# A change to a kernel

A Trainium2 kernel in raw Bass. Each change is traced through the code before it is run; then its result is given, and at the end why.

## The inputs

From the reference program:

~~~python
kernel_name = 'mk_conv_preact_d1_conv_nhwc256_5d8b51'
_drawn_inputs = setup_inputs
def setup_inputs(seed: int = 0):
    np.random.seed(seed)
    _w = jnp.asarray
    def _rec_inputs():
        import jax
        import jax.numpy as jnp
        _gk = jax.random.key(seed)
        x = -0.0003929 + 0.9999 * jax.random.normal(jax.random.fold_in(_gk, 1), (2, 128, 256, 256), jnp.float32)
        return x
    x = _rec_inputs()
    def _L0_conv_setup():
        import jax, jax.numpy as jnp
        import numpy as np
        NUM_HEADS = 4
        key = jax.random.key(seed)
        ks = jax.random.split(key, 5)
        B, T, F, C = (2, 128, 256, 256)
        s = 1.0 / np.sqrt(C)
        return {'x': jax.random.normal(ks[0], (B, T, F, C), jnp.float32), 'w_in': jax.random.normal(ks[1], (3 * C, C), jnp.float32) * s, 'b_in': jax.random.normal(ks[2], (3 * C,), jnp.float32) * 0.01, 'w_out': jax.random.normal(ks[3], (C, C), jnp.float32) * s, 'b_out': jax.random.normal(ks[4], (C,), jnp.float32) * 0.01, 'band': 16}
    _L0_conv_all = _L0_conv_setup()
    _L0_conv_in = {k: v for k, v in _L0_conv_all.items() if k in ('w_in', 'b_in', 'w_out', 'b_out', )}
    del _L0_conv_all
    return {
        "x": x,
        "L0_conv_w_in": _L0_conv_in["w_in"],
        "L0_conv_b_in": _L0_conv_in["b_in"],
        "L0_conv_w_out": _L0_conv_in["w_out"],
        "L0_conv_b_out": _L0_conv_in["b_out"],
    }
def setup_inputs(seed=0):
    import zlib
    import numpy as np
    out = dict(_drawn_inputs(seed))
    spreads = {}
    factors = {'L0_conv_b_in': 4.876, 'L0_conv_b_out': 6.043}
    for name, (base, spread) in spreads.items():
        noise = np.random.default_rng([zlib.crc32(name.encode()), seed]).standard_normal(out[name].shape)
        drawn = base * np.exp(spread * noise) if base else spread * noise
        out[name] = jnp.asarray(drawn.astype(out[name].dtype))
    for name, factor in factors.items():
        out[name] = (out[name] * factor).astype(out[name].dtype)
    return out
~~~

## The kernel

This version passes the check below.

~~~python
from contextlib import ExitStack
import numpy as np
import concourse.bass as bass
from concourse import mybir
from concourse.alu_op_type import AluOpType as ALU
F32 = mybir.dt.float32
F32R = mybir.dt.float32r
ACT = mybir.ActivationFunctionType
AX_X = mybir.AxisListType.X
P = 128
HEADS = 4
BAND = 16
GROUPS = 32
EPS = 1e-5
MASKED = -1e30
QB = 32
KB = 64
TOGETHER = 2
BODY = 2
STAT_RING = 4
CHUNK = 4
def block_order(ring):
    return [(q0, q0) for half in range(2) for q0 in range(QB * half, ring, KB)]
def constants(seq):
    ring = TOGETHER * seq
    mask = np.full((P, ring // QB, KB), MASKED, np.float32)
    for blk, (q0, k0) in enumerate(block_order(ring)):
        q = (q0 + np.arange(QB)) % ring
        k = (k0 - BAND + np.arange(KB)) % ring
        keep = (np.abs(q[:, None] - k[None, :]) <= BAND) & (q[:, None] // seq == k[None, :] // seq)
        mask[:, blk][np.tile(keep, (HEADS, 1))] = 0.0
    unit = np.eye(P, dtype=np.float32)
    size = 2 * P // GROUPS
    average = np.kron(np.eye(GROUPS, dtype=np.float32), np.full((size // 2, size // 2), 1.0 / size, np.float32))
    spread = np.kron(np.eye(GROUPS, dtype=np.float32), np.ones((1, size // 2), np.float32))
    return mask.reshape(P, -1), unit, average, spread
class Pair:
    def __init__(self, fixed, turn=None):
        self.fixed, self.turn = fixed, turn
    def __add__(self, n):
        return Pair(self.fixed + n, self.turn)
    def __sub__(self, n):
        return self + -n
    def over(self, n):
        if self.turn is None:
            return self.fixed // n
        return self.turn * (BODY // n) + self.fixed // n
    def slot(self, n):
        return self.fixed % n
    def counts(self, per_pair=1):
        return (self.over(1) + 1) * per_pair
def banded_attention(nc, x, w_in_t, w_out_t, b_in_c, b_out_r, mask_d, unit_d, average_d, spread_d, out):
    B, R, SEQ, C = x.shape
    D = C // HEADS
    KH = C // P
    RING = TOGETHER * SEQ
    TT = RING // P
    NB = RING // QB
    HB = NB // 2
    W3 = 3 * C
    ROWS = B * R
    PAIRS = ROWS // TOGETHER
    HALF = R // TOGETHER
    QSCALE = float(D) ** -0.5
    assert (B, HEADS * QB, KH, TT, D, KB, RING) == (2, P, 2, 4, 64, 2 * QB, 512) and 2 * BAND == QB
    HALO = BAND
    BLOCKS = block_order(RING)
    GS = C // GROUPS
    CT = CHUNK * SEQ // P
    CHUNKS = R // CHUNK
    HG = GROUPS // KH
    EARLY = 8
    LOOP0, LOOP0_END = EARLY, HALF - EARLY
    LOOP1, LOOP1_END = HALF, PAIRS - BODY
    SUMS = HALF - EARLY
    MEET, COLUMNS, SPREAD, SCALE = SUMS + 1, SUMS + 2, SUMS + 3, SUMS + 4
    assert CHUNKS == 2 * EARLY // BODY + (LOOP0_END - LOOP0) // BODY and CHUNK == TOGETHER * BODY
    assert EARLY % BODY == (LOOP1_END - LOOP1) % BODY == 0 and R % (CHUNK * STAT_RING) == 0 and SCALE + 1 < HALF
    x_blocks = x.rearrange("b r s c -> (b r s) c").rearrange("(m n i) (f j k) -> f i m n j k", n=NB, i=QB, k=KH, j=QB)
    x_pairs = x.rearrange("b (n r) (t p) c -> p (b n) (r t) c", p=P, r=TOGETHER)
    out_pairs = out.rearrange("b (n r) (t p) c -> p (b n) (r t) c", p=P, r=TOGETHER)
    flat = x.rearrange("b r s c -> (b r s) c")
    x_chunks = flat.rearrange("(n p j) c -> p n j c", p=P, j=CT)
    with ExitStack() as ctx:
        def sb(name, shape, dt=F32):
            return ctx.enter_context(nc.sbuf_tensor(name, shape, dt))
        def psum(name, shape):
            return ctx.enter_context(nc.psum_tensor(name, shape, F32))
        def sem(name):
            return ctx.enter_context(nc.semaphore(name))
        unit = sb("unit", [P, P])
        average = sb("average", [P, P])
        spread = sb("spread", [GROUPS, P])
        lanes_mean = sb("lanes_mean", [P, P])
        mask = sb("mask", [P, NB * KB])
        b_in = sb("b_in", [P, W3 // P])
        bq = sb("bq", [P, KH])
        b_out = sb("b_out", [P, C])
        w_in = sb("w_in", [P, KH, W3])
        w_out = sb("w_out", [P, KH, C])
        w_scaled = sb("w_scaled", [P, KH, W3])
        w_hi = [sb(f"w_hi{b}", [P, KH, W3], F32R) for b in range(B)]
        w_lo = [sb(f"w_lo{b}", [P, KH, W3], F32R) for b in range(B)]
        wo_hi = sb("wo_hi", [P, KH, C], F32R)
        wo_lo = sb("wo_lo", [P, KH, C], F32R)
        stat_x = sb("stat_x", [P, STAT_RING, CT, C])
        nat_dev = stat_x[:, 0, 0:2 * GROUPS * CHUNKS // C].rearrange("p j c -> p (j c)").rearrange(
            "p (g n e) -> p g n e", g=GROUPS, e=2)
        moments = sb("moments", [P, KH, R // 2, 6])
        nat_x = sb("nat_x", [P, KH, CT, P])
        nat_moments = sb("nat_moments", [P, GROUPS, CHUNKS, 2, 3])
        nat_sum = sb("nat_sum", [P, GROUPS])
        nat_mean = sb("nat_mean", [P, GROUPS])
        nat_square = sb("nat_square", [P, GROUPS])
        nat_cols = sb("nat_cols", [GROUPS, 2])
        stat = sb("stat", [P, KH, 2])
        neg_mean = [sb(f"neg_mean{b}", [P, 1]) for b in range(B)]
        rstd = sb("rstd", [P, 1])
        variance = sb("variance", [P, 1])
        newton = sb("newton", [P, 1])
        t1 = sb("t1", [P, KH])
        t2 = sb("t2", [P, KH])
        scrap = sb("scrap", [P, 1])
        xr = sb("xr", [P, 2, NB, QB, KH])
        x_turn = sb("x_turn", [P, KH, RING])
        res = sb("res", [P, 2, TT, C])
        xT = sb("xT", [P, 2, 2, KH, HALO + RING], F32R)
        q_sb = sb("q_sb", [P, KH, NB, QB])
        k_sb = sb("k_sb", [P, KH, RING])
        v_even = sb("v_even", [P, 2, TT, C])
        v_odd = sb("v_odd", [P, 2, TT, C])
        score = sb("score", [P, NB, KB])
        peak = sb("peak", [P, NB])
        prob = sb("prob", [P, NB * KB])
        probT = sb("probT", [P, 2, TT, HEADS, 2, QB])
        total = sb("total", [P, NB])
        oT = sb("oT", [P, 2, KH, RING], F32R)
        ring_bank = [psum(f"ring{i}", [P, RING]) for i in range(4)]
        ps_s = psum("ps_s", [P, 2, HB, KB])
        ps_o = psum("ps_o", [P, KH, RING])
        small = ps_s[:, 0].rearrange("p a b -> p (a b)")
        first_in = sem("first_in")
        w_in_here = sem("w_in_here")
        late_in = sem("late_in")
        stat_in = [sem(f"stat_in{i}") for i in range(STAT_RING)]
        stat_turned = sem("stat_turned")
        stat_taken = sem("stat_taken")
        nat_in = [sem(f"nat_in{i}") for i in range(KH)]
        nat_taken = sem("nat_taken")
        fin_dve = sem("fin_dve")
        fin_pe = sem("fin_pe")
        fin_act = sem("fin_act")
        table_back = sem("table_back")
        w_made = sem("w_made")
        zeros_set = sem("zeros_set")
        wo_high_made = sem("wo_high_made")
        wo_split = sem("wo_split")
        bq_made = sem("bq_made")
        pe_idle = sem("pe_idle")
        pool_idle = sem("pool_idle")
        x_in = [sem(f"x_in{i}") for i in range(2)]
        res_in = [sem(f"res_in{i}") for i in range(2)]
        x_turned = sem("x_turned")
        xhi_made = sem("xhi_made")
        xlo_made = sem("xlo_made")
        res_made = sem("res_made")
        qk_done = sem("qk_done")
        k_kept = sem("k_kept")
        q_kept = sem("q_kept")
        x_wrapped = sem("x_wrapped")
        v_done = sem("v_done")
        v_kept = sem("v_kept")
        v_moved = [sem(f"v_moved{i}") for i in range(2)]
        s_done = sem("s_done")
        s_masked = sem("s_masked")
        peak_found = sem("peak_found")
        s_shifted = sem("s_shifted")
        exp_done = sem("exp_done")
        total_made = sem("total_made")
        total_inverted = sem("total_inverted")
        p_made = sem("p_made")
        p_turned = sem("p_turned")
        p_kept = sem("p_kept")
        o_done = sem("o_done")
        ohi_made = sem("ohi_made")
        olo_made = sem("olo_made")
        y_done = sem("y_done")
        y_kept = sem("y_kept")
        y_out = [sem(f"y_out{i}") for i in range(2)]
        FIRST, LATE = 4, 3
        MEANS, VARIANCES, DEVIATIONS = (3, 24), (7, 25), (11, 29)
        SUMMED, CENTRED, COPIED = 16, 21, 23
        READ_MEAN, READ_COLUMNS, READ_CHANNELS = 17, 23, 25
        W_PARTS = [slice(0, C), slice(C, 2 * C), slice(2 * C, W3)]
        X_LOADS = P // QB
        Q_OPS = KH
        P_OPS = 4
        block = ctx.enter_context(nc.Block())
        def main(eng, step, loop0_end=LOOP0_END, loop1_end=LOOP1_END):
            for t in range(LOOP0):
                step(Pair(t), 0)
            with eng.Fori(0, (loop0_end - LOOP0) // BODY) as turn:
                for k in range(BODY):
                    step(Pair(LOOP0 + k, turn), 0)
            for t in range(loop0_end, HALF):
                step(Pair(t), 0)
            with eng.Fori(0, (loop1_end - LOOP1) // BODY) as turn:
                for k in range(BODY):
                    step(Pair(LOOP1 + k, turn), 1)
            for t in range(loop1_end, PAIRS):
                step(Pair(t), 1)
        def quarter(h, s):
            return h ^ s
        def at_step(t, n):
            return t.turn is None and t.fixed == n
        def stand_alone(eng, idle, pair):
            if pair.turn is not None:
                eng.sem_inc(idle, 1)
        def exists(pair):
            return pair.turn is not None or 0 <= pair.fixed < PAIRS
        def batch_of(pair, b):
            return pair.fixed // HALF if pair.turn is None else b
        def later(pair):
            return pair.turn is not None or pair.fixed >= 0
        def nat_units(t, b):
            if b == 1:
                return []
            if t.turn is None and t.fixed < EARLY:
                return [(t.fixed, 0), (t.fixed, 1)]
            if t.turn is not None or t.fixed < SUMS:
                return [(t.over(BODY) + EARLY // BODY, t.fixed % BODY)]
            return []
        @block.sync
        def _(sp):
            for dst, src in ((unit, unit_d), (average, average_d), (b_in, b_in_c), (spread, spread_d)):
                sp.dma_start(dst[:], src).then_inc(first_in, 16)
            def load_stat(place, turn_no, wait):
                if wait is not None:
                    sp.wait_ge(stat_turned, wait)
                sp.dma_start(stat_x[:, place:place + 1], x_chunks[:, bass.ds(turn_no, 1)]).then_inc(stat_in[place], 16)
            for n in range(STAT_RING):
                load_stat(n, n, None)
            with sp.Fori(0, CHUNKS // STAT_RING - 1) as turn:
                for n in range(STAT_RING):
                    load_stat(n, turn * STAT_RING + STAT_RING + n, turn * (4 * STAT_RING) + 4 * (n + 1))
            def load_x(pair):
                if later(pair - 2):
                    sp.wait_ge(x_turned, (pair - 2).counts())
                at = pair.slot(2)
                for f in range(P // QB):
                    sp.dma_start(xr[QB * f:QB * (f + 1), at:at + 1], x_blocks[f, :, bass.ds(pair.over(1), 1)]
                                 ).then_inc(x_in[at], 16)
            def load_res(pair):
                at = pair.slot(2)
                if later(pair - 2):
                    sp.wait_ge(y_out[at], pair.over(2) * 16)
                sp.dma_start(res[:, at:at + 1], x_pairs[:, bass.ds(pair.over(1), 1)]).then_inc(res_in[at], 16)
            def load_nat(chunk, k):
                sp.dma_start(nat_x[:, k:k + 1], x_chunks[:, bass.ds(chunk + CHUNKS, 1), :, P * k:P * (k + 1)]
                             ).then_inc(nat_in[k], 16)
            def next_nat(t, b):
                for chunk, k in nat_units(t, b):
                    if t.turn is not None or chunk + 1 < CHUNKS:
                        sp.wait_ge(nat_taken, chunk * KH + k + 1)
                        load_nat(chunk + 1, k)
            load_x(Pair(0))
            sp.dma_start(w_in[:], w_in_t.rearrange("(p k) n -> p k n", p=P)).then_inc(w_in_here, 16)
            for dst, src in ((mask[:], mask_d), (b_out[:], b_out_r),
                             (w_out[:], w_out_t.rearrange("(k p) n -> p k n", p=P))):
                sp.dma_start(dst, src).then_inc(late_in, 16)
            for n in range(1, 3):
                load_x(Pair(n))
            for k in range(KH):
                load_nat(0, k)
            def step(t, b):
                if exists(t + 3):
                    load_x(t + 3)
                load_res(t)
                if exists(t + 1):
                    move_v(t + 1)
                if later(t - 1):
                    store(t - 1)
                next_nat(t, b)
            def store(pair):
                sp.wait_ge(y_kept, pair.counts(2))
                at = pair.slot(2)
                sp.dma_start(out_pairs[:, bass.ds(pair.over(1), 1)], res[:, at:at + 1]).then_inc(y_out[at], 16)
            def move_v(pair):
                sp.wait_ge(v_kept, pair.counts(2))
                if later(pair - 2):
                    sp.wait_ge(o_done, (pair - 2).counts())
                h = pair.slot(2)
                sp.dma_start(v_odd[0:P - QB, h], v_even[QB:P, h]).then_inc(v_moved[h], 16)
                sp.dma_start(v_odd[P - QB:P, h, 0:TT - 1], v_even[0:QB, h, 1:TT]).then_inc(v_moved[h], 16)
                sp.dma_start(v_odd[P - QB:P, h, TT - 1], v_even[0:QB, h, 0]).then_inc(v_moved[h], 16)
            move_v(Pair(0))
            main(sp, step, LOOP0_END - BODY, LOOP1_END - BODY)
            store(Pair(PAIRS - 1))
            for at in range(2):
                sp.wait_ge(y_out[at], 16 * (PAIRS // 2))
        @block.tensor
        def _(pe):
            def mm(o, l, r, start=True, stop=True):
                return pe.matmul(o, l, r, start=start, stop=stop)
            pe.wait_ge(first_in, 16 * FIRST)
            def turn_chunk(n, before):
                for bank in range(4):
                    k, u = bank // 2, bank % 2
                    if before is not None:
                        pe.wait_ge(stat_taken, before - 4 + bank + 1)
                    for j in range(4):
                        last = pe.transpose(ring_bank[bank][:, P * j:P * (j + 1)],
                                            stat_x[:, n, 4 * u + j].rearrange("p (l k) -> p k l", k=KH)[:, k], unit[:])
                    last.then_inc(stat_turned, 1)
            for n in range(STAT_RING):
                pe.wait_ge(stat_in[n], 16)
                turn_chunk(n, 4 * n if n else None)
            with pe.Fori(0, CHUNKS // STAT_RING - 1) as turn:
                for n in range(STAT_RING):
                    pe.wait_ge(stat_in[n], turn * 16 + 32)
                    turn_chunk(n, turn * (4 * STAT_RING) + 4 * (STAT_RING + n))
            def average_groups():
                pe.wait_ge(fin_dve, 2)
                for k in range(KH):
                    last = mm(small[:, 0:2], average[:], stat[:, k], start=k == 0, stop=k == KH - 1)
                last.then_inc(fin_pe, 1)
                pe.wait_ge(fin_dve, 5)
                for k in range(KH):
                    last = mm(small[:, 8:9], average[:], t2[:, k:k + 1], start=k == 0, stop=k == KH - 1)
                last.then_inc(fin_pe, 1)
            def average_lanes(t):
                if at_step(t, MEET):
                    pe.wait_ge(s_masked, t.counts())
                    pe.wait_ge(fin_dve, SUMMED)
                    mm(small[:, 0:GROUPS], lanes_mean[:], nat_sum[:]).then_inc(fin_pe, 1)
                if at_step(t, COLUMNS):
                    pe.wait_ge(s_masked, t.counts())
                    pe.wait_ge(fin_dve, CENTRED)
                    mm(small[0:GROUPS, 0:1], nat_mean[:], lanes_mean[:, 0:1])
                    mm(small[0:GROUPS, 1:2], nat_square[:], lanes_mean[:, 0:1]).then_inc(fin_pe, 1)
                if at_step(t, SPREAD):
                    pe.wait_ge(s_masked, t.counts())
                    pe.wait_ge(fin_dve, COPIED)
                    mm(small[:, 8:10], spread[:], nat_cols[:]).then_inc(fin_pe, 1)
            def three(o, l_hi, l_lo, r_hi, r_lo, k):
                mm(o, l_hi, r_hi, start=k == 0, stop=False)
                mm(o, l_hi, r_lo, start=False, stop=False)
                return mm(o, l_lo, r_hi, start=False, stop=k == KH - 1)
            def weights_split(pair, b, n):
                if pair.turn is None and pair.fixed % HALF == 0:
                    pe.wait_ge(fin_dve, DEVIATIONS[b] + n)
            def project_q(pair, b):
                weights_split(pair, b, 1)
                pe.wait_ge(xlo_made, pair.counts())
                for m in range(KH):
                    if at_step(pair, 0):
                        pe.wait_ge(stat_taken, 4 * CHUNKS - 3 + m)
                    elif at_step(pair, 1):
                        pe.wait_ge(v_kept, m + 1)
                    elif at_step(pair, 2):
                        pe.wait_ge(v_kept, 2 + m + 1)
                    else:
                        pe.wait_ge(y_kept, (pair - 3).over(1) * 2 + m + 1)
                    turned_product(pair, b, ring_bank[m], m, slice(HALO, HALO + RING))
            def project_k(pair, b):
                weights_split(pair, b, 2)
                pe.wait_ge(x_wrapped, pair.counts())
                for m in range(KH):
                    if at_step(pair, 0):
                        pe.wait_ge(stat_taken, 4 * CHUNKS - 3 + 2 + m)
                    elif at_step(pair, 1):
                        pe.wait_ge(k_kept, m + 1)
                    else:
                        pe.wait_ge(p_kept, (pair - 2).over(1) * P_OPS + P_OPS // 2 * (m + 1))
                    turned_product(pair, b, ring_bank[2 + m], KH + m, slice(0, RING))
            def turned_product(pair, b, bank, m, tokens):
                h = pair.slot(2)
                cols = slice(P * m, P * (m + 1))
                for k in range(KH):
                    last = three(bank[:], w_hi[b][:, k, cols], w_lo[b][:, k, cols],
                                 xT[:, h, 0, k, tokens], xT[:, h, 1, k, tokens], k)
                last.then_inc(qk_done, 1)
            def project_v(pair, b):
                h = pair.slot(2)
                weights_split(pair, b, 3)
                for u in range(2):
                    pe.wait_ge(q_kept, pair.over(1) * KH + u + 1)
                    for n in range(2):
                        t = 2 * u + n
                        cols = slice(P * t, P * (t + 1))
                        for k in range(KH):
                            last = three(ring_bank[u][:, C * n:C * (n + 1)], xT[:, h, 0, k, cols], xT[:, h, 1, k, cols],
                                         w_hi[b][:, k, 2 * C:], w_lo[b][:, k, 2 * C:], k)
                    last.then_inc(v_done, 1)
            def window(ap, start, size):
                if start + size <= RING:
                    return ap[:, start:start + size]
                n = RING - start
                assert n * 2 == size
                return ap.rearrange("p (a b) -> p a b", b=n)[:, ::-(RING // n - 1)]
            def scores(pair):
                pe.wait_ge(q_kept, pair.counts(Q_OPS))
                pe.wait_ge(k_kept, pair.counts(KH))
                if later(pair - 1):
                    pe.wait_ge(s_masked, (pair - 1).counts())
                for n, count in ((MEET, READ_MEAN), (COLUMNS, READ_COLUMNS), (SPREAD, READ_CHANNELS)):
                    if at_step(pair, n + 1):
                        pe.wait_ge(fin_dve, count)
                stand_alone(pe, pe_idle, pair)
                for blk in [HB * (n % 2) + n // 2 for n in range(NB)]:
                    q0, k0 = BLOCKS[blk]
                    s, e = blk // HB, blk % HB
                    for h in range(HEADS):
                        lanes = slice(D * (h % 2), D * (h % 2 + 1))
                        at = QB * quarter(h, s)
                        last = mm(ps_s[at:at + QB, s, e], q_sb[lanes, h // 2, q0 // QB],
                                  window(k_sb[lanes, h // 2], k0, KB))
                last.then_inc(s_done, 1)
            def turn_p(pair):
                pe.wait_ge(p_made, pair.counts())
                for s in range(2):
                    if exists(pair + 1):
                        pe.wait_ge(k_kept, (pair + 1).over(1) * KH + s + 1)
                    else:
                        pe.wait_ge(p_kept, pair.over(1) * P_OPS)
                    for i in range(TT):
                        at = HB * KB * s + P * i
                        last = pe.transpose(ring_bank[2 + s][:, P * i:P * (i + 1)], prob[:, at:at + P], unit[:])
                    last.then_inc(p_turned, 1)
            def weigh_v(pair):
                half = pair.slot(2)
                pe.wait_ge(p_kept, pair.counts(P_OPS))
                pe.wait_ge(v_moved[half], (pair.over(2) + 1) * 48)
                if later(pair - 1):
                    pe.wait_ge(olo_made, (pair - 1).counts(KH))
                stand_alone(pe, pe_idle, pair)
                for s, v in enumerate((v_even, v_odd)):
                    for i in range(TT):
                        for h in range(HEADS):
                            o = ps_o[D * (h % 2):D * (h % 2 + 1), h // 2].rearrange(
                                "p (i c s q) -> p i c s q", c=2, s=2, q=QB)
                            last = mm(o[:, i, :, s],
                                      v[:, half, i, D * h:D * (h + 1)],
                                      probT[:, s, i, quarter(h, s)])
                last.then_inc(o_done, 1)
            def project_out(pair):
                if at_step(pair, 0):
                    pe.wait_ge(wo_split, KH)
                pe.wait_ge(olo_made, pair.counts(KH))
                for u in range(2):
                    if exists(pair + 2):
                        pe.wait_ge(v_kept, (pair + 2).over(1) * 2 + u + 1)
                    else:
                        pe.wait_ge(y_kept, (pair - 1).over(1) * 2 + u + 1)
                    for n in range(2):
                        t = 2 * u + n
                        cols = slice(P * t, P * (t + 1))
                        for k in range(KH):
                            last = three(ring_bank[u][:, C * n:C * (n + 1)], oT[:, 0, k, cols], oT[:, 1, k, cols],
                                         wo_hi[:, k], wo_lo[:, k], k)
                    last.then_inc(y_done, 1)
            average_groups()
            project_q(Pair(0), 0)
            project_k(Pair(0), 0)
            project_v(Pair(0), 0)
            def step(t, b):
                scores(t)
                if later(t - 1):
                    weigh_v(t - 1)
                if exists(t + 1):
                    project_q(t + 1, batch_of(t + 1, b))
                    project_k(t + 1, batch_of(t + 1, b))
                    project_v(t + 1, batch_of(t + 1, b))
                average_lanes(t)
                turn_p(t)
                if later(t - 1):
                    project_out(t - 1)
            main(pe, step)
            weigh_v(Pair(PAIRS - 1))
            project_out(Pair(PAIRS - 1))
        @block.scalar
        def _(act):
            def deviations(b):
                act.wait_ge(fin_dve, VARIANCES[b])
                act.activation(rstd[:], variance[:], ACT.Sqrt).then_inc(fin_act, 1)
            def bring_table():
                act.activation(scrap[:], b_in[:, 0:1], ACT.Exp).then_inc(table_back, 1)
            def split_w(b, n):
                act.wait_ge(w_made, 3 * b + n + 1)
                act.activation(w_hi[b][:, :, W_PARTS[n]], w_scaled[:, :, W_PARTS[n]], ACT.Identity).then_inc(fin_act, 1)
            def x_high(pair, b):
                if pair.turn is None and pair.fixed % HALF == 0:
                    act.wait_ge(fin_dve, MEANS[b])
                if later(pair - 2):
                    act.wait_ge(v_done, (pair - 2).counts(2))
                act.wait_ge(x_turned, pair.counts())
                act.activation(xT[:, pair.slot(2), 0, :, HALO:], x_turn[:], ACT.Identity,
                               bias=neg_mean[b][:, 0:1]).then_inc(xhi_made, 1)
            def keep_k(pair):
                if later(pair - 1):
                    act.wait_ge(s_done, (pair - 1).counts())
                for m in range(KH):
                    act.wait_ge(qk_done, pair.over(1) * 4 + KH + m + 1)
                    act.activation(k_sb[:, m], ring_bank[2 + m][:], ACT.Identity,
                                   bias=b_in[:, KH + m:KH + m + 1]).then_inc(k_kept, 1)
            def keep_q(pair):
                if later(pair - 1):
                    act.wait_ge(s_done, (pair - 1).counts())
                for m in range(KH):
                    act.wait_ge(qk_done, pair.over(1) * 4 + m + 1)
                    act.activation(q_sb[:, m], ring_bank[m][:].rearrange("p (a b) -> p a b", b=QB),
                                   ACT.Identity, bias=bq[:, m:m + 1], scale=QSCALE).then_inc(q_kept, 1)
            def keep_v(pair):
                half = pair.slot(2)
                if later(pair - 2):
                    act.wait_ge(o_done, (pair - 2).counts())
                    act.wait_ge(v_moved[half], pair.over(2) * 48)
                for u in range(2):
                    act.wait_ge(v_done, pair.over(1) * 2 + u + 1)
                    act.activation(v_even[:, half, 2 * u:2 * u + 2],
                                   ring_bank[u][:].rearrange("p (t c) -> p t c", c=C), ACT.Identity).then_inc(v_kept, 1)
            def exponent(pair):
                act.wait_ge(s_shifted, pair.counts())
                if later(pair - 1):
                    act.wait_ge(p_turned, (pair - 1).counts(2))
                act.activation(prob[:], score[:].rearrange("p a b -> p (a b)"), ACT.Exp).then_inc(exp_done, 1)
            def keep_p(pair):
                if later(pair - 1):
                    act.wait_ge(o_done, (pair - 1).counts())
                for s in range(2):
                    act.wait_ge(p_turned, pair.over(1) * 2 + s + 1)
                    for c in range(2):
                        lanes = slice(KB * c, KB * (c + 1))
                        act.activation(probT[lanes, s, :, :, c],
                                       ring_bank[2 + s][lanes].rearrange("p (i h q) -> p i h q", h=HEADS, q=QB),
                                       ACT.Identity).then_inc(p_kept, 1)
            def o_high(pair):
                act.wait_ge(o_done, pair.counts())
                if later(pair - 1):
                    act.wait_ge(y_done, (pair - 1).counts(2))
                for k in range(KH):
                    act.activation(oT[:, 0, k], ps_o[:, k], ACT.Identity,
                                   bias=b_in[:, 2 * KH + k:2 * KH + k + 1]).then_inc(ohi_made, 1)
            act.wait_ge(first_in, 16 * FIRST)
            act.wait_ge(zeros_set, 2)
            act.activation(bq[:], b_in[:, 0:KH], ACT.Identity, scale=QSCALE).then_inc(bq_made, 1)
            act.wait_ge(bq_made, 1)
            x_high(Pair(0), 0)
            deviations(0)
            split_w(0, 0)
            split_w(0, 1)
            split_w(0, 2)
            bring_table()
            keep_q(Pair(0))
            keep_k(Pair(0))
            act.wait_ge(late_in, 16 * LATE)
            for k in range(KH):
                act.activation(wo_hi[:, k], w_out[:, k], ACT.Identity).then_inc(wo_high_made, 1)
            keep_v(Pair(0))
            x_high(Pair(1), 0)
            def step(t, b):
                if later(t - 1):
                    o_high(t - 1)
                exponent(t)
                if exists(t + 1):
                    keep_q(t + 1)
                    keep_k(t + 1)
                    keep_v(t + 1)
                if at_step(t, SPREAD):
                    deviations(1)
                    bring_table()
                if exists(t + 2):
                    x_high(t + 2, batch_of(t + 2, b))
                keep_p(t)
                if at_step(t, SCALE):
                    for n in range(3):
                        split_w(1, n)
            main(act, step)
            o_high(Pair(PAIRS - 1))
        @block.gpsimd
        def _(pool):
            pool.memset(lanes_mean[:], 1.0 / P).then_inc(zeros_set, 1)
            pool.memset(probT[:], 0.0).then_inc(zeros_set, 1)
            pool.wait_ge(late_in, 16 * LATE)
            def residual(pair):
                at = pair.slot(2)
                pool.wait_ge(res_in[at], (pair.over(2) + 1) * 16)
                pool.wait_ge(p_made, pair.counts())
                pool.tensor_tensor(res[:, at], res[:, at], b_out[:].unsqueeze(1).broadcast_to([P, TT, C]),
                                   ALU.add).then_inc(res_made, 1)
            def wrap_x(pair):
                pool.wait_ge(xlo_made, pair.counts())
                stand_alone(pool, pool_idle, pair)
                h = pair.slot(2)
                pool.tensor_copy(xT[:, h, :, :, 0:HALO], xT[:, h, :, :, RING:RING + HALO]).then_inc(x_wrapped, 1)
            wrap_x(Pair(0))
            def step(t, b):
                if exists(t + 1):
                    wrap_x(t + 1)
                residual(t)
            main(pool, step)
        @block.vector
        def _(dve):
            def take_stats(bank, k, pair_no):
                return dve.bn_stats(moments[:, k, bass.ds(pair_no, 1)].rearrange("p a s -> p (a s)"), bank)
            def take_nats(t, b):
                for chunk, k in nat_units(t, b):
                    dve.wait_ge(nat_in[k], (chunk + 1) * 16)
                    for g in range(HG):
                        last = dve.bn_stats(nat_moments[:, HG * k + g, bass.ds(chunk, 1)]
                                            .rearrange("p a e s -> p (a e s)"), nat_x[:, k, :, GS * g:GS * (g + 1)])
                    last.then_inc(nat_taken, 1)
            def then(count, ins):
                ins.then_inc(fin_dve, 1)
                dve.wait_ge(fin_dve, count)
            def entries(tile):
                return tile.rearrange("p g n e -> p g (n e)")
            def gather(t):
                if at_step(t, SUMS):
                    dve.wait_ge(nat_taken, CHUNKS * KH)
                    dve.tensor_reduce(nat_square[:], entries(nat_moments[:, :, :, :, 2]), AX_X, ALU.add
                                      ).then_inc(fin_dve, 1)
                    dve.tensor_reduce(nat_sum[:], entries(nat_moments[:, :, :, :, 1]), AX_X, ALU.add
                                      ).then_inc(fin_dve, 1)
                if at_step(t, MEET):
                    dve.wait_ge(fin_pe, 3)
                    then(17, dve.tensor_scalar(nat_mean[:], small[:, 0:GROUPS], 0.5 / CHUNKS, None, ALU.mult))
                    wide = nat_mean[:].unsqueeze(2).broadcast_to([P, GROUPS, 2 * CHUNKS])
                    then(18, dve.tensor_tensor(entries(nat_dev), entries(nat_moments[:, :, :, :, 1]), wide,
                                               ALU.subtract))
                    then(19, dve.tensor_tensor(nat_dev, nat_dev, nat_dev, ALU.mult))
                    then(20, dve.tensor_reduce(nat_sum[:], entries(nat_dev), AX_X, ALU.add))
                    then(21, dve.scalar_tensor_tensor(out=nat_square[:], in0=nat_square[:], scalar=2.0 / (CT * GS),
                                                      in1=nat_sum[:], op0=ALU.mult, op1=ALU.add))
                if at_step(t, COLUMNS):
                    dve.wait_ge(fin_pe, 4)
                    then(22, dve.tensor_copy(nat_cols[:, 0:1], small[0:GROUPS, 0:1]))
                    then(23, dve.tensor_scalar(nat_cols[:, 1:2], small[0:GROUPS, 1:2], 0.5 / CHUNKS, None, ALU.mult))
                if at_step(t, SPREAD):
                    dve.wait_ge(fin_pe, 5)
                    then(24, dve.tensor_scalar(neg_mean[1][:], small[:, 8:9], -1.0, None, ALU.mult))
                    then(25, dve.tensor_scalar(variance[:], small[:, 9:10], EPS, None, ALU.add))
                    invert(1)
                if at_step(t, SCALE):
                    for n in range(3):
                        scale_w(1, n)
                if at_step(t, SCALE + 1):
                    for n in range(3):
                        low_w(1, n)
            def finish_turned():
                dve.wait_ge(stat_taken, 4 * CHUNKS)
                for k in range(KH):
                    then(1 + k, dve.bn_aggr(stat[:, k], moments[:, k].rearrange("p a s -> p (a s)")))
                dve.wait_ge(fin_pe, 1)
                then(3, dve.tensor_scalar(neg_mean[0][:], small[:, 0:1], -1.0, None, ALU.mult))
                then(4, dve.tensor_scalar(t1[:], stat[:, :, 0], neg_mean[0][:, 0:1], None, ALU.add))
                then(5, dve.tensor_tensor(t2[:], t1[:], t1[:], ALU.mult))
                dve.wait_ge(fin_pe, 2)
                then(6, dve.tensor_scalar(variance[:], small[:, 1:2], EPS, None, ALU.add))
                then(7, dve.tensor_tensor(variance[:], small[:, 8:9], variance[:], ALU.add))
            def invert(b):
                n = VARIANCES[b]
                dve.wait_ge(fin_act, 4 * b + 1)
                then(n + 1, dve.reciprocal(rstd[:], rstd[:]))
                then(n + 2, dve.scalar_tensor_tensor(out=newton[:], in0=rstd[:], scalar=-0.5, in1=rstd[:],
                                                     op0=ALU.mult, op1=ALU.mult))
                then(n + 3, dve.tensor_tensor(newton[:], newton[:], variance[:], ALU.mult))
                then(n + 4, dve.scalar_tensor_tensor(out=rstd[:], in0=newton[:], scalar=1.5, in1=rstd[:],
                                                     op0=ALU.add, op1=ALU.mult))
            def scale_w(b, n):
                dve.tensor_scalar(w_scaled[:, :, W_PARTS[n]], w_in[:, :, W_PARTS[n]],
                                  rstd[:, 0:1], None, ALU.mult).then_inc(w_made, 1)
            def low_w(b, n):
                dve.wait_ge(fin_act, 4 * b + n + 2)
                part = W_PARTS[n]
                dve.tensor_tensor(w_lo[b][:, :, part], w_scaled[:, :, part], w_hi[b][:, :, part].bitcast(F32),
                                  ALU.subtract).then_inc(fin_dve, 1)
            def x_low(pair, b):
                dve.wait_ge(xhi_made, pair.counts())
                dve.scalar_tensor_tensor(out=xT[:, pair.slot(2), 1, :, HALO:], in0=x_turn[:],
                                         scalar=neg_mean[b][:, 0:1],
                                         in1=xT[:, pair.slot(2), 0, :, HALO:].bitcast(F32),
                                         op0=ALU.add, op1=ALU.subtract).then_inc(xlo_made, 1)
            def turn_x(pair):
                dve.wait_ge(x_in[pair.slot(2)], (pair.over(2) + 1) * X_LOADS * 16)
                if later(pair - 1):
                    dve.wait_ge(xlo_made, (pair - 1).counts())
                dve.transpose(x_turn[:].rearrange("p k (n i) -> p k n i", i=QB),
                              xr[:, pair.slot(2)].rearrange("p n j k -> p k n j")).then_inc(x_turned, 1)
            def mask_scores(pair):
                dve.wait_ge(s_done, pair.counts())
                if later(pair - 1):
                    dve.wait_ge(exp_done, (pair - 1).counts())
                dve.tensor_tensor(score[:], ps_s[:].rearrange("p s a b -> p (s a) b"),
                                  mask[:].rearrange("p (a b) -> p a b", b=KB), ALU.add).then_inc(s_masked, 1)
            def find_peaks(pair):
                dve.wait_ge(s_masked, pair.counts())
                dve.tensor_reduce(peak[:], score[:], AX_X, ALU.max).then_inc(peak_found, 1)
            def shift_scores(pair):
                dve.wait_ge(peak_found, pair.counts())
                dve.tensor_tensor(score[:], score[:], peak[:].unsqueeze(2).broadcast_to([P, NB, KB]),
                                  ALU.subtract).then_inc(s_shifted, 1)
            def o_low(pair):
                for k in range(KH):
                    dve.wait_ge(ohi_made, pair.over(1) * KH + k + 1)
                    dve.scalar_tensor_tensor(out=oT[:, 1, k], in0=ps_o[:, k],
                                             scalar=b_in[:, 2 * KH + k:2 * KH + k + 1],
                                             in1=oT[:, 0, k].bitcast(F32),
                                             op0=ALU.add, op1=ALU.subtract).then_inc(olo_made, 1)
            def keep_y(pair):
                dve.wait_ge(res_made, pair.counts())
                at = pair.slot(2)
                for u in range(2):
                    dve.wait_ge(y_done, pair.over(1) * 2 + u + 1)
                    y = res[:, at, 2 * u:2 * u + 2].rearrange("p t c -> p (t c)")
                    dve.tensor_tensor(y, ring_bank[u][:], y, ALU.add).then_inc(y_kept, 1)
            def sum_exps(pair):
                dve.wait_ge(exp_done, pair.counts())
                dve.tensor_reduce(total[:], prob[:].rearrange("p (a b) -> p a b", b=KB), AX_X,
                                  ALU.add).then_inc(total_made, 1)
                dve.wait_ge(total_made, pair.counts())
                dve.reciprocal(total[:], total[:]).then_inc(total_inverted, 1)
            def divide_exps(pair):
                dve.wait_ge(total_inverted, pair.counts())
                p = prob[:].rearrange("p (a b) -> p a b", b=KB)
                dve.tensor_tensor(p, p, total[:].unsqueeze(2).broadcast_to([P, NB, KB]),
                                  ALU.mult).then_inc(p_made, 1)
            with dve.Fori(0, CHUNKS // STAT_RING) as turn:
                for n in range(STAT_RING):
                    for bank in range(4):
                        k, u = bank // 2, bank % 2
                        dve.wait_ge(stat_turned, turn * (4 * STAT_RING) + 4 * n + bank + 1)
                        take_stats(ring_bank[bank][:], k, turn * (2 * STAT_RING) + 2 * n + u).then_inc(stat_taken, 1)
            finish_turned()
            turn_x(Pair(0))
            x_low(Pair(0), 0)
            invert(0)
            dve.wait_ge(w_in_here, 16)
            scale_w(0, 0)
            scale_w(0, 1)
            low_w(0, 0)
            scale_w(0, 2)
            low_w(0, 1)
            low_w(0, 2)
            dve.wait_ge(late_in, 16 * LATE)
            for k in range(KH):
                dve.wait_ge(wo_high_made, k + 1)
                dve.tensor_tensor(wo_lo[:, k], w_out[:, k], wo_hi[:, k].bitcast(F32),
                                  ALU.subtract).then_inc(wo_split, 1)
            turn_x(Pair(1))
            x_low(Pair(1), 0)
            def step(t, b):
                mask_scores(t)
                find_peaks(t)
                shift_scores(t)
                if later(t - 1):
                    o_low(t - 1)
                sum_exps(t)
                divide_exps(t)
                if exists(t + 2):
                    turn_x(t + 2)
                take_nats(t, b)
                gather(t)
                if exists(t + 2):
                    x_low(t + 2, batch_of(t + 2, b))
                if later(t - 1):
                    keep_y(t - 1)
            main(dve, step)
            o_low(Pair(PAIRS - 1))
            keep_y(Pair(PAIRS - 1))
def kernel(**inputs):
    import concourse.bacc as bacc
    from concourse.bass_utils import run_bass_kernel_spmd
    x = np.ascontiguousarray(inputs["x"])
    b_in, b_out = np.asarray(inputs["L0_conv_b_in"]), np.asarray(inputs["L0_conv_b_out"])
    mask, unit, average, spread = constants(x.shape[2])
    arrays = {
        "x": x,
        "w_in_t": np.ascontiguousarray(np.asarray(inputs["L0_conv_w_in"]).T),
        "w_out_t": np.ascontiguousarray(np.asarray(inputs["L0_conv_w_out"]).T),
        "b_in_c": np.ascontiguousarray(b_in.reshape(-1, P).T),
        "b_out_r": np.ascontiguousarray(np.broadcast_to(b_out, (P, b_out.size))),
        "mask": mask, "unit": unit, "average": average, "spread": spread,
    }
    nc = bacc.Bacc("TRN2", target_bir_lowering=False, num_devices=1)
    args = [nc.dram_tensor(f"in_{n}", a.shape, mybir.dt.from_np(a.dtype), kind="ExternalInput").ap()
            for n, a in arrays.items()]
    out = nc.dram_tensor("out", x.shape, F32, kind="ExternalOutput").ap()
    banded_attention(nc, *args, out)
    r = run_bass_kernel_spmd(nc, [{f"in_{n}": a for n, a in arrays.items()}], core_ids=[0])
    return r.results[0]["out"]
~~~

## The check

Each version is built for the chip and then run in the instruction-level simulator with its race detector on. The run must end, and the outputs must be finite and agree with the reference within bounds. A version can fail by a data race, a semaphore race, a deadlock, NaN or inf, wrong values, a read of memory that it has not written, or a refusal by the build. The simulator fills memory that was never written with NaN and refuses most reads of bytes that still belong to an earlier tile.

## Change 1, to the kernel above

~~~diff
--- before.py
+++ after.py
@@ -132,12 +132,12 @@
         score = sb("score", [P, NB, KB])
         peak = sb("peak", [P, NB])
         prob = sb("prob", [P, NB * KB])
-        probT = sb("probT", [P, 2, TT, HEADS, 2, QB])
+        probT = sb("probT", [P, 2, TT, HEADS, QB])
         total = sb("total", [P, NB])
         oT = sb("oT", [P, 2, KH, RING], F32R)
         ring_bank = [psum(f"ring{i}", [P, RING]) for i in range(4)]
         ps_s = psum("ps_s", [P, 2, HB, KB])
-        ps_o = psum("ps_o", [P, KH, RING])
+        ps_o = psum("ps_o", [P, 2, KH, RING // 2])
         small = ps_s[:, 0].rearrange("p a b -> p (a b)")
         first_in = sem("first_in")
         w_in_here = sem("w_in_here")
@@ -156,6 +156,8 @@
         wo_high_made = sem("wo_high_made")
         wo_split = sem("wo_split")
         bq_made = sem("bq_made")
+        bias_carried = sem("bias_carried")
+        bias_added = sem("bias_added")
         pe_idle = sem("pe_idle")
         pool_idle = sem("pool_idle")
         x_in = [sem(f"x_in{i}") for i in range(2)]
@@ -194,7 +196,7 @@
         W_PARTS = [slice(0, C), slice(C, 2 * C), slice(2 * C, W3)]
         X_LOADS = P // QB
         Q_OPS = KH
-        P_OPS = 4
+        P_OPS = 2
         block = ctx.enter_context(nc.Block())
         def main(eng, step, loop0_end=LOOP0_END, loop1_end=LOOP1_END):
             for t in range(LOOP0):
@@ -211,6 +213,8 @@
                 step(Pair(t), 1)
         def quarter(h, s):
             return h ^ s
+        def key_half(rows, c):
+            return rows.rearrange("p k (i c q) -> p c (k i) q", c=2, q=KB)[:, c]
         def at_step(t, n):
             return t.turn is None and t.fixed == n
         def stand_alone(eng, idle, pair):
@@ -328,6 +332,13 @@
                 for k in range(KH):
                     last = mm(small[:, 8:9], average[:], t2[:, k:k + 1], start=k == 0, stop=k == KH - 1)
                 last.then_inc(fin_pe, 1)
+            def carry_bias():
+                pe.wait_ge(late_in, 16 * LATE)
+                for k in range(KH):
+                    last = mm(ps_o[:, 0].rearrange("p k t -> p (k t)")[:, 0:C],
+                              b_in[:, 2 * KH + k:2 * KH + k + 1].broadcast_to([P, P]), w_out[:, k],
+                              start=k == 0, stop=k == KH - 1)
+                last.then_inc(bias_carried, 1)
             def average_lanes(t):
                 if at_step(t, MEET):
                     pe.wait_ge(s_masked, t.counts())
@@ -431,17 +442,18 @@
                 half = pair.slot(2)
                 pe.wait_ge(p_kept, pair.counts(P_OPS))
                 pe.wait_ge(v_moved[half], (pair.over(2) + 1) * 48)
+                if at_step(pair, 0):
+                    pe.wait_ge(bias_added, 1)
                 if later(pair - 1):
                     pe.wait_ge(olo_made, (pair - 1).counts(KH))
                 stand_alone(pe, pe_idle, pair)
                 for s, v in enumerate((v_even, v_odd)):
                     for i in range(TT):
-                        for h in range(HEADS):
-                            o = ps_o[D * (h % 2):D * (h % 2 + 1), h // 2].rearrange(
-                                "p (i c s q) -> p i c s q", c=2, s=2, q=QB)
-                            last = mm(o[:, i, :, s],
-                                      v[:, half, i, D * h:D * (h + 1)],
-                                      probT[:, s, i, quarter(h, s)])
+                        for h, c in [(2 * k + e ^ c, c) for k in range(KH) for e in range(2) for c in range(2)]:
+                            keys = slice(KB * c, KB * (c + 1))
+                            at = KB * i + QB * s
+                            last = mm(ps_o[D * (h % 2):D * (h % 2 + 1), c, h // 2, at:at + QB],
+                                      v[keys, half, i, D * h:D * (h + 1)], probT[keys, s, i, quarter(h, s)])
                 last.then_inc(o_done, 1)
             def project_out(pair):
                 if at_step(pair, 0):
@@ -460,6 +472,7 @@
                                          wo_hi[:, k], wo_lo[:, k], k)
                     last.then_inc(y_done, 1)
             average_groups()
+            carry_bias()
             project_q(Pair(0), 0)
             project_k(Pair(0), 0)
             project_v(Pair(0), 0)
@@ -529,20 +542,17 @@
                     act.wait_ge(o_done, (pair - 1).counts())
                 for s in range(2):
                     act.wait_ge(p_turned, pair.over(1) * 2 + s + 1)
-                    for c in range(2):
-                        lanes = slice(KB * c, KB * (c + 1))
-                        act.activation(probT[lanes, s, :, :, c],
-                                       ring_bank[2 + s][lanes].rearrange("p (i h q) -> p i h q", h=HEADS, q=QB),
-                                       ACT.Identity).then_inc(p_kept, 1)
+                    act.activation(probT[:, s], ring_bank[2 + s][:].rearrange("p (i h q) -> p i h q", h=HEADS, q=QB),
+                                   ACT.Identity).then_inc(p_kept, 1)
             def o_high(pair):
                 act.wait_ge(o_done, pair.counts())
                 if later(pair - 1):
                     act.wait_ge(y_done, (pair - 1).counts(2))
-                for k in range(KH):
-                    act.activation(oT[:, 0, k], ps_o[:, k], ACT.Identity,
-                                   bias=b_in[:, 2 * KH + k:2 * KH + k + 1]).then_inc(ohi_made, 1)
+                for c in range(2):
+                    act.activation(key_half(oT[:, 0], c), ps_o[:, c].rearrange("p k (i q) -> p (k i) q", q=KB),
+                                   ACT.Identity).then_inc(ohi_made, 1)
             act.wait_ge(first_in, 16 * FIRST)
-            act.wait_ge(zeros_set, 2)
+            act.wait_ge(zeros_set, 1)
             act.activation(bq[:], b_in[:, 0:KH], ACT.Identity, scale=QSCALE).then_inc(bq_made, 1)
             act.wait_ge(bq_made, 1)
             x_high(Pair(0), 0)
@@ -580,8 +590,7 @@
         @block.gpsimd
         def _(pool):
             pool.memset(lanes_mean[:], 1.0 / P).then_inc(zeros_set, 1)
-            pool.memset(probT[:], 0.0).then_inc(zeros_set, 1)
-            pool.wait_ge(late_in, 16 * LATE)
+            pool.wait_ge(bias_added, 1)
             def residual(pair):
                 at = pair.slot(2)
                 pool.wait_ge(res_in[at], (pair.over(2) + 1) * 16)
@@ -701,12 +710,10 @@
                 dve.tensor_tensor(score[:], score[:], peak[:].unsqueeze(2).broadcast_to([P, NB, KB]),
                                   ALU.subtract).then_inc(s_shifted, 1)
             def o_low(pair):
-                for k in range(KH):
-                    dve.wait_ge(ohi_made, pair.over(1) * KH + k + 1)
-                    dve.scalar_tensor_tensor(out=oT[:, 1, k], in0=ps_o[:, k],
-                                             scalar=b_in[:, 2 * KH + k:2 * KH + k + 1],
-                                             in1=oT[:, 0, k].bitcast(F32),
-                                             op0=ALU.add, op1=ALU.subtract).then_inc(olo_made, 1)
+                for c in range(2):
+                    dve.wait_ge(ohi_made, pair.over(1) * 2 + c + 1)
+                    dve.tensor_tensor(key_half(oT[:, 1], c), ps_o[:, c].rearrange("p k (i q) -> p (k i) q", q=KB),
+                                      key_half(oT[:, 0], c).bitcast(F32), ALU.subtract).then_inc(olo_made, 1)
             def keep_y(pair):
                 dve.wait_ge(res_made, pair.counts())
                 at = pair.slot(2)
@@ -743,6 +750,9 @@
             low_w(0, 1)
             low_w(0, 2)
             dve.wait_ge(late_in, 16 * LATE)
+            dve.wait_ge(bias_carried, 1)
+            dve.tensor_tensor(b_out[:], ps_o[:, 0].rearrange("p k t -> p (k t)")[:, 0:C], b_out[:],
+                              ALU.add).then_inc(bias_added, 1)
             for k in range(KH):
                 dve.wait_ge(wo_high_made, k + 1)
                 dve.tensor_tensor(wo_lo[:, k], w_out[:, k], wo_hi[:, k].bitcast(F32),
~~~

### Trace

**Step 1. The hunks in order.**
- `probT` loses its 2-wide axis: [P, 2, TT, HEADS, QB]. `ps_o` becomes [P, 2, KH, RING // 2].
- New semaphores are `bias_carried` and `bias_added`. `P_OPS` goes from 4 to 2.
- New `key_half` views `oT` by 64-token halves.
- PE: new `carry_bias` writes `ps_o[:, 0]`. `weigh_v` gains a wait and splits the contraction into 64-row halves.
- ACT: `keep_p` is one op per `s`. `o_high` goes by `c`, without a bias. The `zeros_set` wait drops to 1.
- Pool: the `probT` memset goes, and the wait on `late_in` becomes a wait on `bias_added`.
- DVE: `o_low` goes by `c` as a `tensor_tensor`. A new add updates `b_out` from `ps_o`.

**Step 2. Bank layout of `ps_o`.** One `c` holds 2 × 256 fp32 = 2048 bytes, exactly one bank, so c=0 and c=1 are the two banks. The total stays 4 + 2 + 2 = 8. `carry_bias` writes columns 0..255 of bank c=0, 1 KiB, inside one bank. SBUF shrinks.

**Step 3. Do the 64-row matmuls cover the right outputs?** `2 * k + e ^ c` parses as `(2k+e)^c`. For k=0 the sequence (h,c) is (0,0), (1,1), (1,0), (0,1); for k=1 it is (2,0), (3,1), (3,0), (2,1). Every head meets every `c` once. Per pair there are 2 × 4 × 8 = 64 products, each with `start=True` and its own 32 columns on its own 64 partitions, so nothing accumulates and a cleared bit harms nothing. Columns `64*i + 32*s` for i=3, s=1 are 224..255, the last quarter of 256. No gap is left for a later read.

**Step 4. Are keys paired with the right probabilities?** Block e = 2i + c of half s has q0 = 32s + 128i + 64c. The transpose of `prob[:, at:at+P]` puts that block's 64 keys on partitions 64c..64c+63. `v_even` at i holds halo-shifted tokens 128i + p, so rows 64c onward match for s=0. `v_odd` is shifted by 32 rows and matches s=1. The old form reached the same sum through zeros in the other half, and those zeros are no longer read. `quarter(h, s)` still selects the transposed lane group.

**Step 5. Row tiles in a bank.** Keys 0..63 and 64..127 form different row tiles, and the Trainium skill's PSUM page says that different row tiles must not write one bank at once. Here row tile c writes only bank c, for all h. The operands both start at partition 64c and the output at 64·(h%2), which are allowed tile positions.

**Step 6. Readback.** `key_half(oT[:, 0], c)` has k stride 512 and i stride 128 with count 4, so (k i) merges to 8 rows of 64. The `ps_o[:, c]` view is also [P, 8, 64], with row 4k+i. Token 128i + 64c + q receives column 64i + q: with i=1, c=1, s=1, q=0, the token is 224 and the column is 96, which is 64 + 32. This matches q0 = 32 + 128 + 64 = 224. Values agree in order.

**Step 7. `o_high` and `o_low` ordering.** ACT takes bank 0, then bank 1. DVE waits for `pair.over(1) * 2 + c + 1`: 1 and 2 for pair 0, 15 and 16 for pair 7. DVE reads bank c only after ACT has finished it, so ACT on bank 1 beside DVE on bank 0 is no collision. DVE's read of half 0 of `oT[:, 0]` beside ACT's write of half 1 interleaves in address, yet shares no byte. The passing code already has such unordered interleaving, with `wrap_x` writing halos while `project_q` reads beyond them. `olo_made` still rises by 2, so `counts(KH)` in `weigh_v` and `project_out` means both halves. DVE takes one PSUM operand and one SBUF operand, which is legal.

**Step 8. `P_OPS` arithmetic.** `keep_p` now gives 2 increments per pair. `project_k` waits for `(pair-2).over(1)*2 + m + 1`: at pair 2 that is 1 and 2, the reads of `ring_bank[2]` and `[3]` for pair 0. At pair 10 it is 17 and 18, again pair 8's two ops. In the last `turn_p` (pair 127) it is 254, all ops through pair 126. `weigh_v(0)` waits for 2, and the final one for 256. Each bank is guarded by its own reader. The WAR on `probT` remains closed by `o_done`.

**Step 9. Bias algebra.** Each probability row is divided by its total before use, so the v bias passes through as itself. `carry_bias` forms the sum over k and partition of b_in × w_out. Column 2·KH+k holds channels 128k+p of v, `w_out` is laid out `(k p)`, and `oT` partition D·(h%2)+d at h//2 is channel 128k+p too. The broadcast [P, P] gives that row on all 128 output partitions, the layout `b_out` has. The start flag is set only for k=0 and nothing else uses that bank between. The zero-step stationary read is fp32, and the Trainium skill does not say anything against a repeated source element.

**Step 10. Who orders `b_out` and the first use of `ps_o`?** PE waits for `late_in` 48 before reading `w_out`, having waited on `first_in` for `b_in`. DVE waits for `late_in` and `bias_carried`, then adds in place. Pool reads `b_out` only past `bias_added`. `weigh_v(Pair(0))` runs in the unrolled step 1, so `at_step(pair, 0)` fires and PE overwrites bank 0 only after DVE's read completes. Both waits see one increment from one source.

**Step 11. Can the new waits close a cycle?** `wrap_x(0)` now needs `bias_added`, and PE's `project_k(0)` needs `x_wrapped`. Before its add, DVE needs `fin_pe` 2, `x_in`, `w_in_here`, ACT's three splits, `late_in` and `bias_carried`. ACT issues the splits before `keep_q(Pair(0))`, so they do not need the projections. PE issues `carry_bias` right after `average_groups`, before any projection. SP issues the late loads before `load_x(Pair(2))`, the first such load to wait on `x_turned`. DVE's wait on `wo_high_made`, which follows ACT's `keep_k(0)`, comes after the add. The chain is acyclic.

**Step 12. Removed waits.** `zeros_set` now receives one increment, and ACT waits for 1. `lanes_mean` is still ordered before PE's use at MEET, through ACT's later work. All 128 partitions of `probT[:, s]` are written by `keep_p` before any read, so its missing memset leaves no NaN.

**Step 13. Weighing.** No fault was found. The riskiest new access is the use of `ps_o` bank 0 for the bias product before the loop; `pe.wait_ge(bias_added, 1)` in `weigh_v` closes it. Remaining doubt concerns the zero-step stationary operand. The forecast is a pass.

Verdict before the run: it passes the check (chance of passing: 87 in 100).

### Result

The version passed the check.

## Why change 1 passed

A near version failed with a data race:

~~~text
PsumBankConflict: PSUM bank conflict (core 0): DVE READ(ps_o) and the earlier Activation READ(ps_o) both use PSUM bank 6, partitions 0-31, and nothing orders them: the earlier instruction is Activation instruction #28 and engine DVE is only synchronized with Activation instructions through #27.
Prior Instruction I-6125 : ACT Activation out=[dt.float32r@oT_set+512:[[2048, 128], [1, 512]]] in=[dt.float32@ps_o_set+256:[[1024, 128], [64, 4], [512, 2], [1, 64]], 0, 1, 0] func=ActivationFunctionType.Identity  update:S[ohi_made]++1
[cut]
~~~

From that version to this one:

~~~diff
--- before.py
+++ after.py
@@ -214,8 +214,6 @@
         def quarter(h, s):
             return h ^ s
-        def by_halves(row):
-            return row.rearrange("p (i c q) -> p i c q", c=2, q=KB)
-        def tiles_first(halves):
-            return halves.rearrange("p c (i q) -> p i c q", q=KB)
+        def key_half(rows, c):
+            return rows.rearrange("p k (i c q) -> p c (k i) q", c=2, q=KB)[:, c]
         def at_step(t, n):
             return t.turn is None and t.fixed == n
@@ -551,7 +549,7 @@
                 if later(pair - 1):
                     act.wait_ge(y_done, (pair - 1).counts(2))
-                for k in range(KH):
-                    act.activation(by_halves(oT[:, 0, k]), tiles_first(ps_o[:, :, k]), ACT.Identity
-                                   ).then_inc(ohi_made, 1)
+                for c in range(2):
+                    act.activation(key_half(oT[:, 0], c), ps_o[:, c].rearrange("p k (i q) -> p (k i) q", q=KB),
+                                   ACT.Identity).then_inc(ohi_made, 1)
             act.wait_ge(first_in, 16 * FIRST)
             act.wait_ge(zeros_set, 1)
@@ -713,8 +711,8 @@
                                   ALU.subtract).then_inc(s_shifted, 1)
             def o_low(pair):
-                for k in range(KH):
-                    dve.wait_ge(ohi_made, pair.over(1) * KH + k + 1)
-                    dve.tensor_tensor(by_halves(oT[:, 1, k]), tiles_first(ps_o[:, :, k]),
-                                      by_halves(oT[:, 0, k]).bitcast(F32), ALU.subtract).then_inc(olo_made, 1)
+                for c in range(2):
+                    dve.wait_ge(ohi_made, pair.over(1) * 2 + c + 1)
+                    dve.tensor_tensor(key_half(oT[:, 1], c), ps_o[:, c].rearrange("p k (i q) -> p (k i) q", q=KB),
+                                      key_half(oT[:, 0], c).bitcast(F32), ALU.subtract).then_inc(olo_made, 1)
             def keep_y(pair):
                 dve.wait_ge(res_made, pair.counts())
~~~

The easiest place to break was the readback of `ps_o` after its reshape to [P, 2, KH, RING // 2]. Each `c` is now one 2 KiB bank holding both values of `k`.

ACT and DVE drain it in a staggered way: DVE starts after ACT's first op, while ACT may be running its second. That is safe only if each op stays in one bank. The passing version loops `for c in range(2)` and reads `ps_o[:, c]`. After `dve.wait_ge(ohi_made, pair.over(1) * 2 + c + 1)`, DVE reads bank `c`, which ACT has finished, while ACT is at most in the other one.

The near version looped over `k` and read `ps_o[:, :, k]`. Its ACT operand in the message starts at element 256 and has `[512, 2]`, so the k=1 op touches both banks. DVE had synchronized through Activation #27 but not #28, so likely DVE's k=0 read met ACT's k=1 read in bank 6. Before this change the same loop over `k` was protected by `ps_o[:, k]` being one whole bank.

The deciding rule is the Trainium skill's PSUM page: two engines must not access one bank × quadrant at once, reads against reads included. The message applies the same rule.

The trace in hindsight. The forecast was right. Step 7 decided it: with `c` as the loop variable, "DVE reads bank c only after ACT has finished it", which is the property the near version lacked; step 2 supplied the bank layout. One detail of step 3 is false: columns 224..255 are 32 of 256, the last eighth and not the last quarter; its conclusion that no gap is left still holds. Step 13 named the bias product in bank 0 as the riskiest access; the near run shows the readback order was a sharper one, already closed in step 7. The pass settles, for this check only, the doubt about the zero-step stationary operand in `carry_bias`; on a chip that is not run.

To carry over. When a PSUM tile's axes are reordered, recompute which bank each staggered reader touches: if one engine starts after another's first op rather than its last, each op must stay in a bank × quadrant that the other has finished, even when both only read.
